# A change to a kernel

A Trainium2 kernel in raw Bass. Each change is traced through the code before it is run; then its result is given, and at the end why.

## The inputs

From the reference program:

~~~python
kernel_name = 'mk_adj_preln_d4_adj_512_fc15c1'
~~~

The reference program's inputs, by name, type and shape:

~~~text
x: float32 [64, 256, 512]
adj: float32 [64, 256, 256]
L0_gnn_W: float32 [512, 512]
L0_gnn_a: float32 [1024, 1]
L1_gnn_kernel: float32 [512, 512]
L1_gnn_bias: float32 [512]
L2_gnn_kernel: float32 [512, 512]
L3_gnn_W: float32 [512, 1024]
~~~

## The kernel

This version passes the check below. Parts that the changes do not touch are left out, as marked.

~~~python
from contextlib import ExitStack
import concourse.bass as bass
from concourse import mybir
F32 = mybir.dt.float32
F32R = mybir.dt.float32r
ALU = mybir.AluOpType
ACT = mybir.ActivationFunctionType
AX = mybir.AxisListType
P = 128
LAYERS = 4
STREAMS = 4
MASKED = -9000000000000000.0
SLOPE = 0.2
LN_EPS = 1e-5
DEG_EPS = 1e-6
class Schedule:
    def __init__(self, graphs):
        self.graphs = graphs
        self.turns = graphs // STREAMS
        self.rounds = LAYERS * self.turns + STREAMS - 1
        self.steps = STREAMS * self.rounds
        self.span = STREAMS * LAYERS
        self.first, self.last = -3, self.steps
        self.loop_at = self.span + STREAMS
        whole = next(k for k in range(self.span, self.steps) if not self.valid(k))
        self.loops = (whole - 3 - self.loop_at) // self.span
    def valid(self, k):
        s, r = k % STREAMS, k // STREAMS
        return 0 <= k < self.steps and 0 <= r - s < LAYERS * self.turns
    def layer(self, k):
        return (k // STREAMS - k % STREAMS) % LAYERS if self.valid(k) else None
    def graph(self, k):
        s, r = k % STREAMS, k // STREAMS
        return STREAMS * ((r - s) // LAYERS) + s
    def count(self, k, layers=range(LAYERS)):
        return sum(self.layer(i) in layers for i in range(k + 1) if self.valid(i))
class Step:
    def __init__(self, plan, k, turn):
        self.plan, self.k, self.turn = plan, k, turn
        self.valid, self.layer = plan.valid(k), plan.layer(k)
        self.stream = k % STREAMS
        self.odd = k % 2
        self.g0 = plan.graph(k) if self.valid else None
# ... lines 44 to 52 left out
    def graph(self, ahead=0):
        g = self.g0 + ahead
        return g if self.turn is None else g + STREAMS * self.turn
    def done(self, back=0, layers=range(LAYERS), per=1, part=None):
        def value_at(k):
            k -= back
            if part is None:
                return per * self.plan.count(k, layers)
            return per * self.plan.count(k - 1, layers) + (part + 1 if self.plan.layer(k) in layers else 0)
        return self.affine(value_at)
    def done_by_last(self, layer, per=1):
        def value_at(k):
            before = [i for i in range(k) if self.plan.layer(i) == layer]
            return per * self.plan.count(before[-1]) if before else 0
        return self.affine(value_at)
def gnn_kernel(nc, x, adj, adj_t, w_all, w0_t, a_cols, bias, out):
    G, N, F = x.shape
    NT = N // P
    FT = F // P
    HALF = FT // NT
    plan = Schedule(G)
    L0, L1, L2, L3 = (0,), (1,), (2,), (3,)
    NW = 5
    DOTS = 2 * NT
    with ExitStack() as ctx:
        def sb(name, shape, dt=F32):
            return ctx.enter_context(nc.sbuf_tensor(name, shape, dt))
        def sem(name):
            return ctx.enter_context(nc.semaphore(name))
        w_hi = sb("w_hi", [P, NW, FT, F], F32R)
        w_lo = sb("w_lo", [P, NW, FT, F], F32R)
        v_rows = sb("v_rows", [P, 2, F])
        bias_rows = sb("bias_rows", [P, F])
        ident = sb("ident", [P, P])
        minus_half, ones, ln_eps, minus_one = (sb(n, [P, NT]) for n in ("minus_half", "ones", "ln_eps", "minus_one"))
        carrier = sb("carrier", [P, 1])
        a_sb = sb("a_sb", [P, 2, FT])
        xs = sb("xs", [P, STREAMS, NT, F])
        a_raw = sb("a_raw", [P, STREAMS, NT, N])
        a_hi = sb("a_hi", [P, STREAMS, NT, N], F32R)
# ... lines 93 to 98 left out
        x_in = sb("x_in", [P, 2, NT, F])
        a_rows = sb("a_rows", [P, NT, N])
# ... lines 101 to 106 left out
        t_mean = sb("t_mean", [P, FT, N])
        ht_hi = sb("ht_hi", [P, FT, N], F32R)
        ht_lo = sb("ht_lo", [P, FT, N], F32R)
        recip_rows = sb("recip_rows", [P, N])
        act_out = sb("act_out", [P, 2, NT, F])
        scores = sb("scores", [P, NT, N])
        mask_add = sb("mask_add", [P, NT, N])
# ... lines 114 to 128 left out
        T = ctx.enter_context(nc.psum_tensor("T", [P, FT, N], F32))
        O = ctx.enter_context(nc.psum_tensor("O", [P, 2, NT, F], F32))
        X = ctx.enter_context(nc.psum_tensor("X", [P, 2, F], F32))
        wh_rows = X[:, 0, 0:N]
        recip_psum = X[:, 0, 0:N]
        stage = [xs[:, NT * b:NT * b + NT].rearrange("p s n f -> p (s n) f") for b in range(2)]
        stage_in = [sem(f"stage_in{b}") for b in range(2)]
        consts_in = sem("consts_in")
        x_loaded = [sem(f"x_loaded{b}") for b in range(2)]
        a_loaded = [sem(f"a_loaded{s}") for s in range(STREAMS)]
        rows_loaded = sem("rows_loaded")
        out_stored = [sem(f"out_stored{b}") for b in range(2)]
        w_hi_ready, w_lo_ready = sem("w_hi_ready"), sem("w_lo_ready")
        v_psum_ready, v_ready = sem("v_psum_ready"), sem("v_ready")
        ident_zero, ident_ready, columns_ready = sem("ident_zero"), sem("ident_ready"), sem("columns_ready")
        t_ready, o_ready = sem("t_ready"), sem("o_ready")
        wh_rows_ready, recip_psum_ready, ht_psum_ready = sem("wh_rows_ready"), sem("recip_psum_ready"), sem("ht_psum_ready")
# ... lines 146 to 153 left out
        wh_ready, mask_ready, scores_ready, masked_ready, neg_ready, exp_ready, s_rec_ready, p_hi_ready, p_lo_ready = (
            sem("wh_ready"), sem("mask_ready"), sem("scores_ready"), sem("masked_ready"), sem("neg_ready"),
            sem("exp_ready"), sem("s_rec_ready"), sem("p_hi_ready"), sem("p_lo_ready"))
        t_hi_ready, t_lo_ready, t_mean_ready, recip_rows_ready, ht_hi_ready, ht_lo_ready = (
            sem("t_hi_ready"), sem("t_lo_ready"), sem("t_mean_ready"), sem("recip_rows_ready"),
            sem("ht_hi_ready"), sem("ht_lo_ready"))
        exp_out_ready, elu_neg_ready, affine_ready, relu_ready, dve_finished, elu_ready = (
            sem("exp_out_ready"), sem("elu_neg_ready"), sem("affine_ready"), sem("relu_ready"),
            sem("dve_finished"), sem("elu_ready"))
        def periods(eng):
            for j in range(plan.first, plan.loop_at):
                yield lambda k, j=j: Step(plan, j + k, None)
            with eng.Fori(0, plan.loops) as turn:
                for j in range(plan.loop_at, plan.loop_at + plan.span):
                    yield lambda k, j=j: Step(plan, j + k, turn)
            for j in range(plan.loop_at + plan.span * plan.loops, plan.last + 2):
                yield lambda k, j=j: Step(plan, j + k, None)
        def wait(eng, semaphore, value):
            if isinstance(value, int) and value <= 0:
                return
            eng.wait_ge(semaphore, value)
        def tiles(dram, g):
            return dram[g].rearrange("(m p) f -> p m f", p=P)
        def graph_turn(step, every, ahead=0):
            return step.affine(lambda k: 16 * ((plan.graph(k) + ahead) // every + 1))
        def free_act_out(eng, k):
            wait(eng, elu_ready, k.done(2, layers=L0, per=NT))
            wait(eng, dve_finished, k.done(2, per=NT))
            wait(eng, out_stored[k.odd], k.affine(lambda i: 16 * sum(
                plan.layer(e) == 3 for e in range(i - 1) if e % 2 == i % 2)))
        block = ctx.enter_context(nc.Block())
        @block.sync
        def _(sp):
            w_tiles = [w_all[i].rearrange("(c p) n -> p c n", p=P) for i in range(NW)]
            order = [w0_t.rearrange("(c p) n -> p c n", p=P)] + w_tiles
            sp.dma_start(a_sb[:], a_cols).then_inc(consts_in, 16)
            sp.dma_start(bias_rows[:], bias.partition_broadcast(P)).then_inc(consts_in, 16)
            for n, source in enumerate(order):
                if n == 2:
                    sp.wait_ge(v_psum_ready, 1)
                    for g in range(2):
                        sp.dma_start(x_in[:, g], tiles(x, g)).then_inc(x_loaded[g], 16)
                        sp.dma_start(a_raw[:, g], tiles(adj_t, g)).then_inc(a_loaded[g], 16)
                    sp.dma_start(a_rows[:], tiles(adj, 0)).then_inc(rows_loaded, 16)
                elif n > 2:
                    sp.wait_ge(w_lo_ready, n - 2)
                sp.dma_start(stage[n % 2], source).then_inc(stage_in[n % 2], 16)
            for s in range(2, STREAMS):
                sp.dma_start(a_raw[:, s], tiles(adj_t, s)).then_inc(a_loaded[s], 16)
            for step in periods(sp):
                done = step(-1)
                if done.layer == 3:
                    sp.wait_ge(dve_finished, done.done(per=NT))
                    sp.dma_start(tiles(out, done.graph()), act_out[:, done.odd]).then_inc(out_stored[done.stream % 2], 16)
                if done.layer == 0 and done.g0 + 2 < G:
                    sp.wait_ge(dve_finished, done.done(per=NT))
                    sp.dma_start(x_in[:, done.stream % 2], tiles(x, done.graph(2))).then_inc(x_loaded[done.stream % 2], 16)
                att = step(2)
                if att.layer == 0 and att.g0 + 1 < G:
                    sp.wait_ge(deg_ready, att.done(layers=L0))
                    sp.dma_start(a_rows[:], tiles(adj, att.graph(1))).then_inc(rows_loaded, 16)
                pre = step(3)
                if pre.layer == 2 and pre.g0 + STREAMS < G:
                    sp.wait_ge(a_lo_ready, pre.done(layers=L2))
                    sp.dma_start(a_raw[:, pre.stream], tiles(adj_t, pre.graph(STREAMS))).then_inc(a_loaded[pre.stream], 16)
            for b in range(2):
                sp.wait_ge(out_stored[b], 16 * (G // 2))
        @block.tensor
        def _(pe):
            def product(psum, pairs):
                last = None
                for n, (s_hi, s_lo, m_hi, m_lo) in enumerate(pairs):
                    for i, (s, m) in enumerate(((s_hi, m_hi), (s_hi, m_lo), (s_lo, m_hi))):
                        last = nc.tensor.matmul(psum, s, m, start=(n == 0 and i == 0),
                                                stop=(n == len(pairs) - 1 and i == 2))
                return last
            pe.wait_ge(consts_in, 32)
            pe.wait_ge(stage_in[0], 16)
            for v in range(2):
                for c in range(FT):
                    last = nc.tensor.matmul(X[:, v], a_sb[:, v, c:c + 1].to_broadcast([P, P]), stage[0][:, c],
                                            start=(c == 0), stop=(c == FT - 1))
            last.then_inc(v_psum_ready, 1)
            pe.wait_ge(ident_ready, 1)
            pe.wait_ge(v_ready, 1)
            pe.wait_ge(w_hi_ready, NW)
            pe.wait_ge(w_lo_ready, NW)
            def transpose_h(k, half):
                for f in range(HALF * half, HALF * half + HALF):
                    for m in range(NT):
                        c = (f % HALF) * N + m * P
                        last = nc.tensor.transpose(X[:, 1 - half, c:c + P], h[:, k.odd, m, f * P:f * P + P], ident[:])
                last.then_inc(ht_psum_ready, 1)
            def gather(k):
                if k.layer == 3:
                    wait(pe, deg_recip_ready, k.done(layers=L0))
                    wait(pe, scores_ready, k.done(layers=L0, per=NT))
                    wait(pe, ht_lo_ready, k.done(1, layers=L3, per=2))
                    for m in range(NT):
                        last = nc.tensor.transpose(recip_psum[:, m * P:m * P + P],
                                                   deg_recip[:, k.stream, m:m + 1].to_broadcast([P, P]), ident[:])
                    last.then_inc(recip_psum_ready, 1)
                    wait(pe, h_ready, k.done(per=NT))
                    transpose_h(k, 0)
                wait(pe, h_hi_ready, k.done(per=NT))
                wait(pe, h_lo_ready, k.done(per=NT))
                if k.layer == 0:
                    wait(pe, p_lo_ready, k.done(layers=L0, per=NT))
                    m_hi, m_lo = p_hi, p_lo
                else:
                    m_hi, m_lo = a_hi[:, k.stream], a_lo[:, k.stream]
                if k.layer == 1:
                    wait(pe, ah_hi_ready, k.done(layers=L1, per=2))
                    wait(pe, ah_lo_ready, k.done(layers=L1, per=2))
                if k.layer == 2:
                    wait(pe, a_hi_ready, k.done(layers=L2))
                    wait(pe, a_lo_ready, k.done(layers=L2))
                for b in range(2):
                    wait(pe, t_lo_ready, k.done(1, per=2, part=b))
                    for f in range(HALF * b, HALF * b + HALF):
                        c = slice(f * P, f * P + P)
                        last = product(T[:, f], [(h_hi[:, k.odd, m, c], h_lo[:, k.odd, m, c], m_hi[:, m], m_lo[:, m])
                                                 for m in range(NT)])
                    last.then_inc(t_ready, 1)
                if k.layer == 3:
                    wait(pe, recip_rows_ready, k.done(layers=L3))
                    transpose_h(k, 1)
            def spread_scores(k):
                wait(pe, wh_ready, k.done(layers=L0, per=DOTS))
                wait(pe, scores_ready, k.done(1, layers=L0, per=NT))
                wait(pe, ht_lo_ready, k.done(1, layers=L3, per=2))
                for m in range(NT):
                    last = nc.tensor.transpose(wh_rows[:, m * P:m * P + P],
                                               wh[:, k.g0 % 2, 0, m:m + 1].to_broadcast([P, P]), ident[:])
                last.then_inc(wh_rows_ready, 1)
            def project(k):
                for n in range(NT):
                    c = slice(n * P, n * P + P)
                    wait(pe, dve_finished, k.done(2, per=NT, part=n))
                    pairs = []
                    if k.layer == 3:
                        if n == 0:
                            wait(pe, ht_hi_ready, k.done(layers=L3, per=2))
                            wait(pe, ht_lo_ready, k.done(layers=L3, per=2))
                        pairs += [(ht_hi[:, f, c], ht_lo[:, f, c], w_hi[:, 3, f], w_lo[:, 3, f]) for f in range(FT)]
                    if n == 0:
                        wait(pe, t_hi_ready, k.done(per=2))
                        wait(pe, t_lo_ready, k.done(per=2))
                    w = {0: 0, 1: 1, 2: 2, 3: 4}[k.layer]
                    pairs += [(t_hi[:, k.odd, f, c], t_lo[:, k.odd, f, c], w_hi[:, w, f], w_lo[:, w, f]) for f in range(FT)]
                    product(O[:, k.odd, n], pairs).then_inc(o_ready, 1)
            for step in periods(pe):
                if step(1).valid:
                    gather(step(1))
                if step(2).layer == 0:
                    spread_scores(step(2))
                if step(0).valid:
                    project(step(0))
        def flat_blocks(t):
            flat = t.rearrange("p m n -> p (m n)")
            diag = t.rearrange("p m (b c) -> p (m b) c", b=NT)[:, 0:NT * NT:NT + 1]
            return diag, flat[:, P:NT * N - P]
        @block.scalar
        def _(act):
            for n in range(NW):
                b = (n + 1) % 2
                act.wait_ge(stage_in[b], 16 * ((n + 1) // 2 + 1))
                nc.scalar.copy(w_hi[:, n], stage[b]).then_inc(w_hi_ready, 1)
            def finish(k):
                if k.layer == 0:
                    for n in range(NT):
                        wait(act, o_ready, k.done(per=NT, part=n))
                        if n == 0:
                            free_act_out(act, k)
                        nc.scalar.activation(act_out[:, k.odd, n], O[:, k.odd, n], ACT.Exp).then_inc(exp_out_ready, 1)
                    for n in range(NT):
                        wait(act, exp_out_ready, k.done(layers=L0, per=NT, part=n))
                        nc.scalar.activation(act_out[:, k.odd, n], act_out[:, k.odd, n], ACT.Relu, bias=1.0,
                                             scale=-1.0).then_inc(elu_neg_ready, 1)
                if k.layer == 2:
                    for n in range(NT):
                        wait(act, o_ready, k.done(per=NT, part=n))
                        if n == 0:
                            free_act_out(act, k)
                            wait(act, row_mask_ready, k.done(layers=L2))
                        nc.scalar.activation(act_out[:, k.odd, n], O[:, k.odd, n], ACT.Relu,
                                             scale=row_mask[:, k.stream, n:n + 1]).then_inc(relu_ready, 1)
            def gather(k):
                wait(act, o_ready, k.done(2, per=NT))
                if k.layer == 3:
                    wait(act, recip_psum_ready, k.done(layers=L3))
                    wait(act, t_mean_ready, k.done(1, layers=L3, per=2))
                    nc.scalar.copy(recip_rows[:], recip_psum).then_inc(recip_rows_ready, 1)
                    for b in range(2):
                        wait(act, t_mean_ready, k.done(layers=L3, per=2, part=b))
                        c = slice(HALF * b, HALF * b + HALF)
                        nc.scalar.copy(t_hi[:, k.odd, c], t_mean[:, c]).then_inc(t_hi_ready, 1)
                    wait(act, o_ready, k.done_by_last(3, per=NT))
                    for half in range(2):
                        wait(act, ht_psum_ready, k.done(layers=L3, per=2, part=half))
                        nc.scalar.copy(ht_hi[:, HALF * half:HALF * half + HALF],
                                       X[:, 1 - half].rearrange("p (f n) -> p f n", f=HALF)).then_inc(ht_hi_ready, 1)
                    return
                for b in range(2):
                    wait(act, t_ready, k.done(per=2, part=b))
                    c = slice(HALF * b, HALF * b + HALF)
                    nc.scalar.copy(t_hi[:, k.odd, c], T[:, c]).then_inc(t_hi_ready, 1)
# ... lines 361 to 365 left out
            def prepare(k):
                if k.layer == 1:
                    diag, rest = flat_blocks(a_hi[:, k.stream])
                    raw_diag, raw_rest = flat_blocks(a_raw[:, k.stream])
                    wait(act, t_ready, k.done(8, per=2))
                    wait(act, a_loaded[k.stream], graph_turn(k, STREAMS))
                    nc.scalar.copy(rest, raw_rest).then_inc(ah_hi_ready, 1)
                    wait(act, diag_ready, k.done(layers=L1))
                    nc.scalar.copy(diag, a_diag[:]).then_inc(ah_hi_ready, 1)
                if k.layer == 2:
                    diag, _ = flat_blocks(a_hi[:, k.stream])
                    raw_diag, _ = flat_blocks(a_raw[:, k.stream])
                    wait(act, t_ready, k.done(4, per=2))
                    nc.scalar.copy(diag, raw_diag).then_inc(a_hi_ready, 1)
                wait(act, ln_ready, k.done())
                wait(act, h_lo_ready, k.done(2, per=NT))
                wait(act, wh_ready, k.done(2, layers=L0, per=DOTS))
                wait(act, ht_psum_ready, k.done(2, layers=L3, per=2))
                wait(act, t_ready, k.done(2, per=2))
                source = x_in[:, k.g0 % 2] if k.layer == 0 else xs[:, k.stream]
                for m in range(NT):
                    scale, shift = ln_scale[:, k.odd, m:m + 1], ln_bias[:, k.odd, m:m + 1]
                    total = h_sum[:, k.stream, m:m + 1] if k.layer == 2 else None
                    nc.scalar.activation(h[:, k.odd, m], source[:, m], ACT.Relu, bias=shift, scale=scale,
                                         accum_out=total).then_inc(h_ready, 1)
                    nc.scalar.activation(h_hi[:, k.odd, m], source[:, m], ACT.Relu, bias=shift,
                                         scale=scale).then_inc(h_hi_ready, 1)
            for step in periods(act):
                if step(-1).valid:
                    finish(step(-1))
                if step(1).valid:
                    gather(step(1))
                if step(2).layer == 0:
                    exps(step(2))
                if step(3).valid:
                    prepare(step(3))
        @block.vector
        def _(dve):
            for n in range(NW):
                b = (n + 1) % 2
                dve.wait_ge(w_hi_ready, n + 1)
                nc.vector.tensor_tensor(w_lo[:, n], stage[b], w_hi[:, n].bitcast(F32), ALU.subtract).then_inc(w_lo_ready, 1)
                if n == 0:
                    dve.wait_ge(v_psum_ready, 1)
                    nc.vector.tensor_copy(v_rows[:], X[:]).then_inc(v_ready, 1)
            def add_mask(k):
                wait(dve, wh_ready, k.done(layers=L0, per=DOTS))
                wait(dve, a_loaded[k.stream], graph_turn(k, STREAMS))
                nc.vector.tensor_scalar(mask_add[:], a_raw[:, k.stream], 0.5, MASKED, ALU.is_le,
                                        ALU.mult).then_inc(mask_ready, 1)
            def finish(k):
                if k.layer in (1, 3):
                    free_act_out(dve, k)
                for n in range(NT):
                    here, psum, state = act_out[:, k.odd, n], O[:, k.odd, n], xs[:, k.stream, n]
                    if k.layer != 2:
                        wait(dve, o_ready, k.done(per=NT, part=n))
                    if k.layer == 0:
                        wait(dve, exp_out_ready, k.done(layers=L0, per=NT, part=n))
                        nc.vector.scalar_tensor_tensor(state, psum, 0.0, x_in[:, k.g0 % 2, n], ALU.max,
                                                       ALU.add).then_inc(dve_finished, 1)
                    if k.layer == 1:
                        nc.vector.scalar_tensor_tensor(here, psum, deg_rsqrt[:, k.stream, n:n + 1], bias_rows[:],
                                                       ALU.mult, ALU.add).then_inc(affine_ready, 1)
                    if k.layer == 2:
                        wait(dve, relu_ready, k.done(layers=L2, per=NT, part=n))
                        nc.vector.tensor_tensor(state, here, state, ALU.add).then_inc(dve_finished, 1)
                    if k.layer == 3:
                        nc.vector.scalar_tensor_tensor(here, psum, 0.0, state, ALU.max, ALU.add).then_inc(dve_finished, 1)
                if k.layer == 1:
                    for n in range(NT):
                        wait(dve, affine_ready, k.done(layers=L1, per=NT, part=n))
                        nc.vector.scalar_tensor_tensor(xs[:, k.stream, n], act_out[:, k.odd, n], 0.0,
                                                       xs[:, k.stream, n], ALU.max, ALU.add).then_inc(dve_finished, 1)
# ... lines 440 to 450 left out
            def softmax_parts(k):
# ... lines 452 to 455 left out
                for m in range(NT):
                    nc.vector.tensor_scalar(p_hi[:, m], scores[:, m], s_rec[:, m:m + 1], None,
                                            ALU.mult).then_inc(p_hi_ready, 1)
                for m in range(NT):
                    wait(dve, p_hi_ready, k.done(layers=L0, per=NT, part=m))
                    nc.vector.scalar_tensor_tensor(p_lo[:, m], scores[:, m], s_rec[:, m:m + 1],
                                                   p_hi[:, m].bitcast(F32), ALU.mult, ALU.subtract).then_inc(p_lo_ready, 1)
            def gather(k):
                if k.layer == 3:
                    wait(dve, recip_rows_ready, k.done(layers=L3))
                    wait(dve, t_hi_ready, k.done(1, per=2))
                    for b in range(2):
                        c = slice(HALF * b, HALF * b + HALF)
                        wait(dve, t_ready, k.done(per=2, part=b))
                        nc.vector.tensor_tensor(t_mean[:, c], T[:, c], recip_rows[:].unsqueeze(1).to_broadcast([P, HALF, N]),
                                                ALU.mult).then_inc(t_mean_ready, 1)
                for b in range(2):
                    c = slice(HALF * b, HALF * b + HALF)
                    whole = t_mean if k.layer == 3 else T
                    wait(dve, t_hi_ready, k.done(per=2, part=b))
                    nc.vector.tensor_tensor(t_lo[:, k.odd, c], whole[:, c], t_hi[:, k.odd, c].bitcast(F32),
                                            ALU.subtract).then_inc(t_lo_ready, 1)
                if k.layer == 3:
                    for half in range(2):
                        transposed(k, half)
            def transposed(k, half):
                c = slice(HALF * half, HALF * half + HALF)
                wait(dve, ht_hi_ready, k.done(layers=L3, per=2, part=half))
                nc.vector.tensor_tensor(ht_lo[:, c], X[:, 1 - half].rearrange("p (f n) -> p f n", f=HALF),
                                        ht_hi[:, c].bitcast(F32), ALU.subtract).then_inc(ht_lo_ready, 1)
            def degrees(k):
                wait(dve, rows_loaded, k.affine(lambda i: 16 * (plan.graph(i) + 1)))
                nc.vector.tensor_reduce(deg[:, k.stream], a_rows[:], AX.X, ALU.add).then_inc(deg_ready, 1)
                wait(dve, deg_ready, k.done(layers=L0))
                nc.vector.tensor_scalar(deg_floor[:, k.stream], deg[:, k.stream], DEG_EPS, None,
                                        ALU.max).then_inc(deg_floor_ready, 1)
                wait(dve, deg_floor_ready, k.done(layers=L0))
                nc.vector.reciprocal(deg_recip[:, k.stream], deg_floor[:, k.stream]).then_inc(deg_recip_ready, 1)
            def statistics(k):
                if k.layer == 0:
                    source = x_in[:, k.g0 % 2]
                    wait(dve, x_loaded[k.g0 % 2], graph_turn(k, 2))
                else:
                    source = xs[:, k.stream]
                    if k.layer == 1:
                        wait(dve, elu_ready, k.done(4, layers=L0, per=NT))
                    else:
                        wait(dve, dve_finished, k.done(4, per=NT))
                wait(dve, ln_ready, k.done(2))
                for m in range(NT):
                    nc.vector.bn_stats(ln_stats[:, k.odd, m], source[:, m]).then_inc(stats_ready, 1)
                wait(dve, stats_ready, k.done(per=NT))
                nc.vector.memset(carrier[:], 0.0)
                for m in range(NT):
                    nc.vector.bn_aggr(ln_mv[:, k.odd, m], ln_stats[:, k.odd, m]).then_inc(mv_ready, 1)
            def prepare(k):
# ... lines 512 to 531 left out
                if k.layer == 0:
                    for m in range(NT):
                        wait(dve, h_ready, k.done(per=NT, part=m))
                        for v in range(2):
                            n = 2 * m + v
                            wait(dve, wh_ready, k.done(layers=L0, per=DOTS, part=n - 2) if n >= 2
                                 else k.done(1, layers=L0, per=DOTS))
                            nc.vector.tensor_tensor_reduce(
                                out=(scores, mask_add)[v][:].rearrange("p m n -> p (m n)"), in0=h[:, k.odd, m],
                                in1=v_rows[:, v], scale=1.0, scalar=0.0, op0=ALU.mult, op1=ALU.add,
                                accum_out=wh[:, k.g0 % 2, v, m:m + 1]).then_inc(wh_ready, 1)
            for step in periods(dve):
                if step(2).layer == 0:
                    add_mask(step(2))
                if step(-1).valid:
                    finish(step(-1))
# ... lines 548 to 551 left out
                if step(2).layer == 0:
                    softmax_parts(step(2))
                    degrees(step(2))
                if step(3).valid:
                    statistics(step(3))
                    prepare(step(3))
        @block.gpsimd
        def _(pool):
            nc.gpsimd.memset(ident[:], 0.0).then_inc(ident_zero, 1)
            for tile, value in ((minus_half, -0.5), (ones, 1.0), (ln_eps, LN_EPS), (minus_one, -1.0)):
                nc.gpsimd.memset(tile[:], value).then_inc(columns_ready, 1)
            pool.wait_ge(ident_zero, 1)
            nc.gpsimd.affine_select(out=ident[:], in_=ident[:], compare_op=ALU.not_equal, fill=1.0, base=0,
                                    pattern=[[-1, P]], channel_multiplier=1).then_inc(ident_ready, 1)
            pool.wait_ge(columns_ready, 4)
            def finish(k):
                if k.layer == 0:
                    for n in range(NT):
                        wait(pool, dve_finished, k.done(per=NT, part=n))
                        wait(pool, elu_neg_ready, k.done(layers=L0, per=NT, part=n))
                        nc.gpsimd.tensor_tensor(xs[:, k.stream, n], xs[:, k.stream, n], act_out[:, k.odd, n],
                                                ALU.subtract).then_inc(elu_ready, 1)
            def degrees(k):
                wait(pool, deg_ready, k.done(layers=L0))
                nc.gpsimd.tensor_tensor(deg_one[:, k.stream], deg[:, k.stream], ones[:], ALU.add).then_inc(deg_one_ready, 1)
                wait(pool, deg_one_ready, k.done(layers=L0))
                nc.gpsimd.tensor_tensor(deg_rsqrt[:, k.stream], deg_one[:, k.stream], minus_half[:],
                                        ALU.pow).then_inc(deg_rsqrt_ready, 1)
            def prepare(k):
                b = k.odd
                wait(pool, h_ready, k.done(2, per=NT))
                wait(pool, h_hi_ready, k.done(2, per=NT))
                wait(pool, mv_ready, k.done(per=NT))
                nc.gpsimd.tensor_tensor(ln_var[:, b], ln_mv[:, b, :, 1], ln_eps[:], ALU.add).then_inc(ln_part, 1)
                wait(pool, ln_part, k.done(per=3, part=0))
                scale = ln_rstd[:, b] if k.layer == 1 else ln_scale[:, b]
                nc.gpsimd.tensor_tensor(scale, ln_var[:, b], minus_half[:], ALU.pow).then_inc(ln_part, 1)
                wait(pool, ln_part, k.done(per=3, part=1))
                if k.layer == 1:
                    wait(pool, deg_rsqrt_ready, k.done(layers=L0))
                    nc.gpsimd.tensor_tensor(ln_scale[:, b], ln_rstd[:, b], deg_rsqrt[:, k.stream],
                                            ALU.mult).then_inc(ln_scaled, 1)
                    wait(pool, ln_scaled, k.done(layers=L1))
                nc.gpsimd.tensor_tensor(ln_ms[:, b], ln_mv[:, b, :, 0], ln_scale[:, b], ALU.mult).then_inc(ln_part, 1)
                wait(pool, ln_part, k.done(per=3, part=2))
                nc.gpsimd.tensor_tensor(ln_bias[:, b], ln_ms[:, b], minus_one[:], ALU.mult).then_inc(ln_ready, 1)
                for m in range(NT):
                    wait(pool, h_ready, k.done(per=NT, part=m))
                    wait(pool, h_hi_ready, k.done(per=NT, part=m))
                    wait(pool, t_ready, k.done(2, per=2))
                    nc.gpsimd.tensor_tensor(h_lo[:, b, m], h[:, b, m], h_hi[:, b, m].bitcast(F32),
                                            ALU.subtract).then_inc(h_lo_ready, 1)
            for step in periods(pool):
                if step(-1).valid:
                    finish(step(-1))
                if step(2).layer == 0:
                    degrees(step(2))
                if step(3).valid:
                    prepare(step(3))
def kernel(x, adj, L0_gnn_W, L0_gnn_a, L1_gnn_kernel, L1_gnn_bias, L2_gnn_kernel, L3_gnn_W):
    import numpy as np
    import concourse.bacc as bacc
    from concourse.bass_utils import run_bass_kernel_spmd
    x, adj = np.asarray(x), np.asarray(adj)
    w3_t = np.asarray(L3_gnn_W).T
    f = x.shape[-1]
    arrays = {
        "x": np.ascontiguousarray(x),
        "adj": np.ascontiguousarray(adj),
        "adj_t": np.ascontiguousarray(adj.transpose(0, 2, 1)),
        "w_all": np.ascontiguousarray(np.stack([np.asarray(L0_gnn_W), np.asarray(L1_gnn_kernel),
                                                np.asarray(L2_gnn_kernel), w3_t[:f], w3_t[f:]])),
        "w0_t": np.ascontiguousarray(np.asarray(L0_gnn_W).T),
        "a_cols": np.ascontiguousarray(np.asarray(L0_gnn_a).reshape(2, f // 128, 128).transpose(2, 0, 1)),
        "bias": np.ascontiguousarray(np.asarray(L1_gnn_bias)),
    }
    nc = bacc.Bacc("TRN2", target_bir_lowering=False, num_devices=1)
    aps = {n: nc.dram_tensor(n, a.shape, F32, kind="ExternalInput").ap() for n, a in arrays.items()}
    out = nc.dram_tensor("out", x.shape, F32, kind="ExternalOutput").ap()
    gnn_kernel(nc, out=out, **aps)
# ... lines 632 to 634 left out
~~~

## The check

Each version is built for the chip and then run in the instruction-level simulator with its race detector on. The run must end, and the outputs must be finite and agree with the reference within bounds. A version can fail by a data race, a semaphore race, a deadlock, NaN or inf, wrong values, a read of memory that it has not written, or a refusal by the build. The simulator fills memory that was never written with NaN and refuses most reads of bytes that still belong to an earlier tile.

## Change 1, to the kernel above

~~~diff
--- before.py
+++ after.py
@@ -13,6 +13,7 @@
 SLOPE = 0.2
 LN_EPS = 1e-5
 DEG_EPS = 1e-6
+WEIGHTS = 5
 class Schedule:
     def __init__(self, graphs):
         self.graphs = graphs
@@ -65,28 +66,33 @@
             before = [i for i in range(k) if self.plan.layer(i) == layer]
             return per * self.plan.count(before[-1]) if before else 0
         return self.affine(value_at)
-def gnn_kernel(nc, x, adj, adj_t, w_all, w0_t, a_cols, bias, out):
+class Period:
+    def __init__(self, plan, j, turn):
+        self.plan, self.j, self.turn = plan, j, turn
+        self.half = j + 3 if 0 <= j + 3 < 2 * WEIGHTS else None
+    def __call__(self, n):
+        return Step(self.plan, self.j + n, self.turn)
+def gnn_kernel(nc, x, adj, adj_t, w_all, a_vecs, bias, out):
     G, N, F = x.shape
     NT = N // P
     FT = F // P
     HALF = FT // NT
     plan = Schedule(G)
-    L0, L1, L2, L3 = (0,), (1,), (2,), (3,)
-    NW = 5
+    L0, L1, L2, L3, L012 = (0,), (1,), (2,), (3,), (0, 1, 2)
     DOTS = 2 * NT
     with ExitStack() as ctx:
         def sb(name, shape, dt=F32):
             return ctx.enter_context(nc.sbuf_tensor(name, shape, dt))
         def sem(name):
             return ctx.enter_context(nc.semaphore(name))
-        w_hi = sb("w_hi", [P, NW, FT, F], F32R)
-        w_lo = sb("w_lo", [P, NW, FT, F], F32R)
+        w_hi = sb("w_hi", [P, WEIGHTS, FT, F], F32R)
+        w_lo = sb("w_lo", [P, WEIGHTS, FT, F], F32R)
         v_rows = sb("v_rows", [P, 2, F])
         bias_rows = sb("bias_rows", [P, F])
         ident = sb("ident", [P, P])
         minus_half, ones, ln_eps, minus_one = (sb(n, [P, NT]) for n in ("minus_half", "ones", "ln_eps", "minus_one"))
         carrier = sb("carrier", [P, 1])
-        a_sb = sb("a_sb", [P, 2, FT])
+        v_cols = sb("v_cols", [P, 2, FT])
         xs = sb("xs", [P, STREAMS, NT, F])
         a_raw = sb("a_raw", [P, STREAMS, NT, N])
         a_hi = sb("a_hi", [P, STREAMS, NT, N], F32R)
@@ -131,15 +137,17 @@
         X = ctx.enter_context(nc.psum_tensor("X", [P, 2, F], F32))
         wh_rows = X[:, 0, 0:N]
         recip_psum = X[:, 0, 0:N]
-        stage = [xs[:, NT * b:NT * b + NT].rearrange("p s n f -> p (s n) f") for b in range(2)]
-        stage_in = [sem(f"stage_in{b}") for b in range(2)]
+        stage = [xs[:, 2], xs[:, 3], t_mean[:].rearrange("p (c f) n -> p c (f n)", c=HALF)]
+        def half_weight(i):
+            return i // 2, slice(HALF * (i % 2), HALF * (i % 2) + HALF)
+        stage_in = [sem(f"stage_in{b}") for b in range(len(stage))]
         consts_in = sem("consts_in")
         x_loaded = [sem(f"x_loaded{b}") for b in range(2)]
         a_loaded = [sem(f"a_loaded{s}") for s in range(STREAMS)]
         rows_loaded = sem("rows_loaded")
         out_stored = [sem(f"out_stored{b}") for b in range(2)]
         w_hi_ready, w_lo_ready = sem("w_hi_ready"), sem("w_lo_ready")
-        v_psum_ready, v_ready = sem("v_psum_ready"), sem("v_ready")
+        v_cols_ready, v_psum_ready, v_ready = sem("v_cols_ready"), sem("v_psum_ready"), sem("v_ready")
         ident_zero, ident_ready, columns_ready = sem("ident_zero"), sem("ident_ready"), sem("columns_ready")
         t_ready, o_ready = sem("t_ready"), sem("o_ready")
         wh_rows_ready, recip_psum_ready, ht_psum_ready = sem("wh_rows_ready"), sem("recip_psum_ready"), sem("ht_psum_ready")
@@ -154,20 +162,20 @@
         wh_ready, mask_ready, scores_ready, masked_ready, neg_ready, exp_ready, s_rec_ready, p_hi_ready, p_lo_ready = (
             sem("wh_ready"), sem("mask_ready"), sem("scores_ready"), sem("masked_ready"), sem("neg_ready"),
             sem("exp_ready"), sem("s_rec_ready"), sem("p_hi_ready"), sem("p_lo_ready"))
-        t_hi_ready, t_lo_ready, t_mean_ready, recip_rows_ready, ht_hi_ready, ht_lo_ready = (
-            sem("t_hi_ready"), sem("t_lo_ready"), sem("t_mean_ready"), sem("recip_rows_ready"),
+        t_hi_ready, t_lo_ready, mean_lo_ready, t_mean_ready, recip_rows_ready, ht_hi_ready, ht_lo_ready = (
+            sem("t_hi_ready"), sem("t_lo_ready"), sem("mean_lo_ready"), sem("t_mean_ready"), sem("recip_rows_ready"),
             sem("ht_hi_ready"), sem("ht_lo_ready"))
         exp_out_ready, elu_neg_ready, affine_ready, relu_ready, dve_finished, elu_ready = (
             sem("exp_out_ready"), sem("elu_neg_ready"), sem("affine_ready"), sem("relu_ready"),
             sem("dve_finished"), sem("elu_ready"))
         def periods(eng):
             for j in range(plan.first, plan.loop_at):
-                yield lambda k, j=j: Step(plan, j + k, None)
+                yield Period(plan, j, None)
             with eng.Fori(0, plan.loops) as turn:
                 for j in range(plan.loop_at, plan.loop_at + plan.span):
-                    yield lambda k, j=j: Step(plan, j + k, turn)
+                    yield Period(plan, j, turn)
             for j in range(plan.loop_at + plan.span * plan.loops, plan.last + 2):
-                yield lambda k, j=j: Step(plan, j + k, None)
+                yield Period(plan, j, None)
         def wait(eng, semaphore, value):
             if isinstance(value, int) and value <= 0:
                 return
@@ -184,23 +192,27 @@
         block = ctx.enter_context(nc.Block())
         @block.sync
         def _(sp):
-            w_tiles = [w_all[i].rearrange("(c p) n -> p c n", p=P) for i in range(NW)]
-            order = [w0_t.rearrange("(c p) n -> p c n", p=P)] + w_tiles
-            sp.dma_start(a_sb[:], a_cols).then_inc(consts_in, 16)
+            def load_half(i):
+                w, c = half_weight(i)
+                b = i % len(stage)
+                if i >= len(stage):
+                    sp.wait_ge(w_lo_ready, i - len(stage) + 1)
+                sp.dma_start(stage[b], w_all[w].rearrange("(c p) n -> p c n", p=P)[:, c]).then_inc(stage_in[b], 16)
+            sp.dma_start(v_rows[:].rearrange("p v n -> p (v n)"),
+                         a_vecs.rearrange("v n -> (v n)").partition_broadcast(P)).then_inc(consts_in, 16)
+            load_half(0)
+            load_half(1)
+            for g in range(2):
+                sp.dma_start(x_in[:, g], tiles(x, g)).then_inc(x_loaded[g], 16)
+                sp.dma_start(a_raw[:, g], tiles(adj_t, g)).then_inc(a_loaded[g], 16)
+            sp.dma_start(a_rows[:], tiles(adj, 0)).then_inc(rows_loaded, 16)
             sp.dma_start(bias_rows[:], bias.partition_broadcast(P)).then_inc(consts_in, 16)
-            for n, source in enumerate(order):
-                if n == 2:
-                    sp.wait_ge(v_psum_ready, 1)
-                    for g in range(2):
-                        sp.dma_start(x_in[:, g], tiles(x, g)).then_inc(x_loaded[g], 16)
-                        sp.dma_start(a_raw[:, g], tiles(adj_t, g)).then_inc(a_loaded[g], 16)
-                    sp.dma_start(a_rows[:], tiles(adj, 0)).then_inc(rows_loaded, 16)
-                elif n > 2:
-                    sp.wait_ge(w_lo_ready, n - 2)
-                sp.dma_start(stage[n % 2], source).then_inc(stage_in[n % 2], 16)
+            load_half(2)
             for s in range(2, STREAMS):
                 sp.dma_start(a_raw[:, s], tiles(adj_t, s)).then_inc(a_loaded[s], 16)
             for step in periods(sp):
+                if step.half is not None and step.half > 2:
+                    load_half(step.half)
                 done = step(-1)
                 if done.layer == 3:
                     sp.wait_ge(dve_finished, done.done(per=NT))
@@ -227,17 +239,13 @@
                         last = nc.tensor.matmul(psum, s, m, start=(n == 0 and i == 0),
                                                 stop=(n == len(pairs) - 1 and i == 2))
                 return last
-            pe.wait_ge(consts_in, 32)
-            pe.wait_ge(stage_in[0], 16)
+            pe.wait_ge(ident_ready, 1)
+            pe.wait_ge(v_cols_ready, 2 * FT)
             for v in range(2):
                 for c in range(FT):
-                    last = nc.tensor.matmul(X[:, v], a_sb[:, v, c:c + 1].to_broadcast([P, P]), stage[0][:, c],
-                                            start=(c == 0), stop=(c == FT - 1))
+                    last = nc.tensor.transpose(X[:, v, c * P:c * P + P], v_cols[:, v, c:c + 1].to_broadcast([P, P]), ident[:])
             last.then_inc(v_psum_ready, 1)
-            pe.wait_ge(ident_ready, 1)
             pe.wait_ge(v_ready, 1)
-            pe.wait_ge(w_hi_ready, NW)
-            pe.wait_ge(w_lo_ready, NW)
             def transpose_h(k, half):
                 for f in range(HALF * half, HALF * half + HALF):
                     for m in range(NT):
@@ -269,15 +277,13 @@
                     wait(pe, a_hi_ready, k.done(layers=L2))
                     wait(pe, a_lo_ready, k.done(layers=L2))
                 for b in range(2):
-                    wait(pe, t_lo_ready, k.done(1, per=2, part=b))
+                    wait(pe, t_lo_ready, k.done(1, layers=L012, per=2, part=b))
+                    wait(pe, t_mean_ready, k.done(1, layers=L3, per=2, part=b))
                     for f in range(HALF * b, HALF * b + HALF):
                         c = slice(f * P, f * P + P)
                         last = product(T[:, f], [(h_hi[:, k.odd, m, c], h_lo[:, k.odd, m, c], m_hi[:, m], m_lo[:, m])
                                                  for m in range(NT)])
                     last.then_inc(t_ready, 1)
-                if k.layer == 3:
-                    wait(pe, recip_rows_ready, k.done(layers=L3))
-                    transpose_h(k, 1)
             def spread_scores(k):
                 wait(pe, wh_ready, k.done(layers=L0, per=DOTS))
                 wait(pe, scores_ready, k.done(1, layers=L0, per=NT))
@@ -286,8 +292,14 @@
                     last = nc.tensor.transpose(wh_rows[:, m * P:m * P + P],
                                                wh[:, k.g0 % 2, 0, m:m + 1].to_broadcast([P, P]), ident[:])
                 last.then_inc(wh_rows_ready, 1)
-            def project(k):
+            def project(k, following):
+                w = {0: 0, 1: 1, 2: 2, 3: 4}[k.layer]
+                if k.turn is None:
+                    wait(pe, w_lo_ready, 2 * w + 2)
                 for n in range(NT):
+                    if n == 1 and following.layer == 3:
+                        wait(pe, recip_rows_ready, following.done(layers=L3))
+                        transpose_h(following, 1)
                     c = slice(n * P, n * P + P)
                     wait(pe, dve_finished, k.done(2, per=NT, part=n))
                     pairs = []
@@ -298,8 +310,8 @@
                         pairs += [(ht_hi[:, f, c], ht_lo[:, f, c], w_hi[:, 3, f], w_lo[:, 3, f]) for f in range(FT)]
                     if n == 0:
                         wait(pe, t_hi_ready, k.done(per=2))
-                        wait(pe, t_lo_ready, k.done(per=2))
-                    w = {0: 0, 1: 1, 2: 2, 3: 4}[k.layer]
+                        wait(pe, *((mean_lo_ready, k.done(layers=L3, per=2)) if k.layer == 3 else
+                                   (t_lo_ready, k.done(layers=L012, per=2))))
                     pairs += [(t_hi[:, k.odd, f, c], t_lo[:, k.odd, f, c], w_hi[:, w, f], w_lo[:, w, f]) for f in range(FT)]
                     product(O[:, k.odd, n], pairs).then_inc(o_ready, 1)
             for step in periods(pe):
@@ -308,17 +320,25 @@
                 if step(2).layer == 0:
                     spread_scores(step(2))
                 if step(0).valid:
-                    project(step(0))
+                    project(step(0), step(1))
+                elif step(1).layer == 3:
+                    wait(pe, recip_rows_ready, step(1).done(layers=L3))
+                    transpose_h(step(1), 1)
         def flat_blocks(t):
             flat = t.rearrange("p m n -> p (m n)")
             diag = t.rearrange("p m (b c) -> p (m b) c", b=NT)[:, 0:NT * NT:NT + 1]
             return diag, flat[:, P:NT * N - P]
         @block.scalar
         def _(act):
-            for n in range(NW):
-                b = (n + 1) % 2
-                act.wait_ge(stage_in[b], 16 * ((n + 1) // 2 + 1))
-                nc.scalar.copy(w_hi[:, n], stage[b]).then_inc(w_hi_ready, 1)
+            def split_weight(i):
+                w, c = half_weight(i)
+                b = i % len(stage)
+                act.wait_ge(stage_in[b], 16 * (i // len(stage) + 1))
+                nc.scalar.copy(w_hi[:, w, c], stage[b]).then_inc(w_hi_ready, 1)
+            def spread_recip(k):
+                wait(act, recip_psum_ready, k.done(layers=L3))
+                wait(act, mean_lo_ready, k.done(1, layers=L3, per=2))
+                nc.scalar.copy(recip_rows[:], recip_psum).then_inc(recip_rows_ready, 1)
             def finish(k):
                 if k.layer == 0:
                     for n in range(NT):
@@ -341,9 +361,6 @@
             def gather(k):
                 wait(act, o_ready, k.done(2, per=NT))
                 if k.layer == 3:
-                    wait(act, recip_psum_ready, k.done(layers=L3))
-                    wait(act, t_mean_ready, k.done(1, layers=L3, per=2))
-                    nc.scalar.copy(recip_rows[:], recip_psum).then_inc(recip_rows_ready, 1)
                     for b in range(2):
                         wait(act, t_mean_ready, k.done(layers=L3, per=2, part=b))
                         c = slice(HALF * b, HALF * b + HALF)
@@ -391,23 +408,41 @@
                     nc.scalar.activation(h_hi[:, k.odd, m], source[:, m], ACT.Relu, bias=shift,
                                          scale=scale).then_inc(h_hi_ready, 1)
             for step in periods(act):
+                if step(1).layer == 3:
+                    spread_recip(step(1))
                 if step(-1).valid:
                     finish(step(-1))
+                if step(3).layer == 0:
+                    prepare(step(3))
                 if step(1).valid:
                     gather(step(1))
                 if step(2).layer == 0:
                     exps(step(2))
-                if step(3).valid:
+                if step(3).layer in (1, 2, 3):
                     prepare(step(3))
+                if step.half is not None:
+                    split_weight(step.half)
         @block.vector
         def _(dve):
-            for n in range(NW):
-                b = (n + 1) % 2
-                dve.wait_ge(w_hi_ready, n + 1)
-                nc.vector.tensor_tensor(w_lo[:, n], stage[b], w_hi[:, n].bitcast(F32), ALU.subtract).then_inc(w_lo_ready, 1)
-                if n == 0:
-                    dve.wait_ge(v_psum_ready, 1)
-                    nc.vector.tensor_copy(v_rows[:], X[:]).then_inc(v_ready, 1)
+            def split_weight(i):
+                w, c = half_weight(i)
+                dve.wait_ge(w_hi_ready, i + 1)
+                nc.vector.tensor_tensor(w_lo[:, w, c], stage[i % len(stage)], w_hi[:, w, c].bitcast(F32),
+                                        ALU.subtract).then_inc(w_lo_ready, 1)
+            def weight_vectors():
+                dve.wait_ge(consts_in, 16)
+                for c in range(FT):
+                    dve.wait_ge(stage_in[c // HALF], 16)
+                    for v in range(2):
+                        if c:
+                            dve.wait_ge(v_cols_ready, 2 * c + v - 1)
+                        nc.vector.tensor_tensor_reduce(
+                            out=(scores, mask_add)[v][:].rearrange("p m n -> p (m n)"), in0=stage[c // HALF][:, c % HALF],
+                            in1=v_rows[:, v], scale=1.0, scalar=0.0, op0=ALU.mult, op1=ALU.add,
+                            accum_out=v_cols[:, v, c:c + 1]).then_inc(v_cols_ready, 1)
+                dve.wait_ge(v_psum_ready, 1)
+                nc.vector.tensor_copy(v_rows[:], X[:]).then_inc(v_ready, 1)
+            weight_vectors()
             def add_mask(k):
                 wait(dve, wh_ready, k.done(layers=L0, per=DOTS))
                 wait(dve, a_loaded[k.stream], graph_turn(k, STREAMS))
@@ -416,6 +451,8 @@
             def finish(k):
                 if k.layer in (1, 3):
                     free_act_out(dve, k)
+                if k.layer == 1 and k.turn is None:
+                    dve.wait_ge(consts_in, 32)
                 for n in range(NT):
                     here, psum, state = act_out[:, k.odd, n], O[:, k.odd, n], xs[:, k.stream, n]
                     if k.layer != 2:
@@ -463,7 +500,7 @@
             def gather(k):
                 if k.layer == 3:
                     wait(dve, recip_rows_ready, k.done(layers=L3))
-                    wait(dve, t_hi_ready, k.done(1, per=2))
+                    wait(dve, mean_lo_ready, k.done(1, layers=L3, per=2))
                     for b in range(2):
                         c = slice(HALF * b, HALF * b + HALF)
                         wait(dve, t_ready, k.done(per=2, part=b))
@@ -474,7 +511,7 @@
                     whole = t_mean if k.layer == 3 else T
                     wait(dve, t_hi_ready, k.done(per=2, part=b))
                     nc.vector.tensor_tensor(t_lo[:, k.odd, c], whole[:, c], t_hi[:, k.odd, c].bitcast(F32),
-                                            ALU.subtract).then_inc(t_lo_ready, 1)
+                                            ALU.subtract).then_inc(mean_lo_ready if k.layer == 3 else t_lo_ready, 1)
                 if k.layer == 3:
                     for half in range(2):
                         transposed(k, half)
@@ -541,6 +578,8 @@
                                 in1=v_rows[:, v], scale=1.0, scalar=0.0, op0=ALU.mult, op1=ALU.add,
                                 accum_out=wh[:, k.g0 % 2, v, m:m + 1]).then_inc(wh_ready, 1)
             for step in periods(dve):
+                if step(3).layer == 0:
+                    statistics(step(3))
                 if step(2).layer == 0:
                     add_mask(step(2))
                 if step(-1).valid:
@@ -552,9 +591,12 @@
                 if step(2).layer == 0:
                     softmax_parts(step(2))
                     degrees(step(2))
+                if step(3).layer in (1, 2, 3):
+                    statistics(step(3))
                 if step(3).valid:
-                    statistics(step(3))
                     prepare(step(3))
+                if step.half is not None:
+                    split_weight(step.half)
         @block.gpsimd
         def _(pool):
             nc.gpsimd.memset(ident[:], 0.0).then_inc(ident_zero, 1)
@@ -621,8 +663,7 @@
         "adj_t": np.ascontiguousarray(adj.transpose(0, 2, 1)),
         "w_all": np.ascontiguousarray(np.stack([np.asarray(L0_gnn_W), np.asarray(L1_gnn_kernel),
                                                 np.asarray(L2_gnn_kernel), w3_t[:f], w3_t[f:]])),
-        "w0_t": np.ascontiguousarray(np.asarray(L0_gnn_W).T),
-        "a_cols": np.ascontiguousarray(np.asarray(L0_gnn_a).reshape(2, f // 128, 128).transpose(2, 0, 1)),
+        "a_vecs": np.ascontiguousarray(np.asarray(L0_gnn_a).reshape(2, f)),
         "bias": np.ascontiguousarray(np.asarray(L1_gnn_bias)),
     }
     nc = bacc.Bacc("TRN2", target_bir_lowering=False, num_devices=1)
~~~

### Trace

1. The hunks in order.
- `WEIGHTS`, `Period`: new `half = j + 3` for ten half weights. The `periods` yields change to match.
- Signature and SBUF: `a_sb`, `w0_t` and `a_cols` go; `v_cols` and `a_vecs` come.
- `stage`: three slots, `xs[:, 2]`, `xs[:, 3]` and `t_mean`. `stage_in` has three semaphores.
- Semaphores: `v_cols_ready` and `mean_lo_ready` added.
- SP: preamble reordered. `consts_in` is incremented by the `v_rows` load and by the later `bias_rows` load. Halves 3 to 9 load inside the periods.
- PE: weight vectors by transposes into X. The T reuse wait is split over `t_lo_ready` and `t_mean_ready`. The second `transpose_h` moves into `project`.
- ACT: `split_weight`, `spread_recip`; layer-0 `prepare` moves ahead of `gather` and `exps`.
- DVE: `split_weight`, `weight_vectors`, a `consts_in` wait of 32 in `finish`; layer-0 `statistics` moves to the front.
- Host: `a_vecs` is `[2, f]`. The Pool program is untouched.

2. Shapes. `scores` viewed flat must match a row of F, and `flat_blocks` fits NT=2, N=256, F=512, giving FT=4, HALF=2. `xs[:, 2]` is [128, 2, 512]. `t_mean` [128, 4, 256] rearranged with c=2 is [128, 2, 512]. A half weight is [128, 2, 512]. All agree.

3. Do staged weights collide with state? Half i is split in period j=i-3, so the last is i=9 at j=6. Stream 2 is first valid at k=10 and stream 3 at k=15, so their `xs` writes come in `finish` at j=11 and j=16. `t_mean` is first written for k=12, the first layer 3, at j=11. Half 3 reuses slot 0 after `w_lo_ready` >= 1; half 9 after >= 7. DVE waits `w_hi_ready` before each subtract, so both readers are covered. It closes on `sp.wait_ge(w_lo_ready, i - len(stage) + 1)`.

4. Are weights ready for PE? Layer 0 at k=0 waits for 2, layer 1 at k=4 for 4, layer 2 at k=8 for 6, layer 3 at k=12 for 10. DVE reaches these counts at j=-2, 0, 2 and 6. In the loop (`turn` set) the wait is skipped, but PE has already seen 10 at j=12. Closed by `wait(pe, w_lo_ready, 2 * w + 2)`.

5. Weight vectors. With W0 rows on partitions, the dot with the broadcast `v_rows` gives W0·a in `v_cols[:, v, c]`. The transpose of a broadcast column puts that value along each X row. Scratch reuse waits on `2 * c + v - 1`, the op two back. PE waits for all eight, and DVE waits `v_psum_ready` before overwriting `v_rows`. The values are right.

6. Does `dve.wait_ge(consts_in, 16)` name one DMA? SP issues the `v_rows` load, then halves 0 and 1, five other loads and `bias_rows`, with no wait between. Both constant loads add 16 to `consts_in`. The Trainium skill's DMA page says completion is not FIFO per issuing engine, and that two DMAs in flight on one semaphore can fill the count together. Eight increments from each would pass the wait with `v_rows` partly unwritten. The previous code waited only for 32. This is a possible semaphore race, dependent on whether the transfers overlap and on how the detector treats one queue.

7. The split of `t_lo_ready`. For k-1 in layers 0 to 2, T is last read by the `t_lo` subtract; for layer 3 it is last read by the `t_mean` product. PE waits on exactly those. `recip_rows` is rewritten after `mean_lo_ready` of the preceding layer 3, which follows its `t_mean` products. Closed.

8. Can `spread_scores` overwrite X[:, 0] between the reciprocal transposes and the late `transpose_h(following, 1)`? That needs step(1) in layer 3 and step(2) in layer 0. From k to k+1 the layer drops by one, or stays equal when the stream wraps 3 to 0. After 3 comes 2 or 3, so the pair never occurs. The transpose itself follows `wait(pe, recip_rows_ready, ...)`. Closed.

9. Reordered ACT. Can layer-0 `prepare(step(3))` run before `gather(step(1))` and `exps(step(2))`? It begins with `wait(act, ln_ready, k.done())`, which needs Pool's `prepare` of the same step. Pool's period order is `finish(step(-1))`, `degrees(step(2))` when that is layer 0, then `prepare(step(3))`. So the question is whether step(2) and step(3) are ever both layer 0.

10. Hand run. k=15 has s=3, r=3: (3-3)%4=0. k=16 has s=0, r=4: 4%4=0. A positive number of loop turns needs `whole` at least 39, hence at least three turns of graphs, so k=16 is valid. Period j=13 therefore has step(2)=15 and step(3)=16, both layer 0, with step(1)=14 (s=2, r=3) in layer 1.

11. Period j=13 by engine.
- DVE: `statistics(16)`, `add_mask(15)`, `finish(12)`, left-out calls, `softmax_parts(15)`, `degrees(15)`, `prepare(16)`.
- ACT: `finish(12)` is empty for layer 3, then `prepare(16)`, `gather(14)`, `exps(15)`.
- Pool: `finish(12)` empty, `degrees(15)`, `prepare(16)`.

ACT stops at `ln_ready` for k=16; only Pool `prepare(16)` supplies its last increment. Pool stops first at `wait(pool, deg_ready, k.done(layers=L0))`. Layer-0 steps through 15 are 0, 5, 10 and 15, so the value is 4. The fourth increment is DVE's `tensor_reduce` in `degrees(15)`.

12. Can DVE reach `degrees(15)`? The four left-out lines of its loop are the only place where its defined `gather` can be called, since every other loop line is printed. They stand before `degrees`. `gather(14)` contains `wait(dve, t_hi_ready, k.done(per=2, part=b))`, and ACT increments that in `gather(14)`, after the blocked `prepare(16)`. The cycle is ACT `prepare(16)` -> Pool `degrees(15)` -> DVE `degrees(15)` -> DVE `gather(14)` -> ACT `gather(14)` -> ACT `prepare(16)`. Moving `statistics(16)` forward supplies `mv_ready`, but Pool is stuck before its wait on it.

13. Was the cycle there before? Formerly ACT did `gather(14)` and `exps(15)` before `prepare(16)`, so DVE got through to `degrees(15)`, Pool continued, and `ln_ready` arrived. The ACT move alone closes the ring. The earlier periods with layer-0 step(3), j=-3, 2 and 7, have no layer-0 step(2), so they get through.

14. SP. Halves 3 to 9 wait on `w_lo_ready` values produced three periods earlier, and SP's `deg_ready` and `dve_finished` waits match DVE work of the same period without needing a later load. No second ring there.

15. Ranking. The `consts_in` mix comes earlier in time but is only possible, depending on overlap and detector treatment. The three-engine ring at j=13 holds on every schedule. The forecast is a hang, with a semaphore race as the runner-up.

Verdict before the run: it deadlocks (chance of passing: 3 in 100).

### Result

The version failed with a semaphore race.

~~~text
SemaphoreRace: DVE (I-5131) waits for semaphore $103 consts_in >= 16, which can be met by SP (I-52) (incremented it to 16) and also by SP (I-60) (incremented it to 32): on hardware the wait may pass after either.
~~~

## Trying a fix

Step 6 found it: DVE I-5131 is the wait for `consts_in` ($103) at 16, SP I-52 the `v_rows` load, I-60 the `bias_rows` load reaching 32. Bias needs its own semaphore. Steps 10 to 12 also hold: Pool must run `prepare(16)` before `degrees(15)`.

~~~diff
--- before.py
+++ after.py
@@ -142,5 +142,5 @@
             return i // 2, slice(HALF * (i % 2), HALF * (i % 2) + HALF)
         stage_in = [sem(f"stage_in{b}") for b in range(len(stage))]
-        consts_in = sem("consts_in")
+        consts_in, bias_in = sem("consts_in"), sem("bias_in")
         x_loaded = [sem(f"x_loaded{b}") for b in range(2)]
         a_loaded = [sem(f"a_loaded{s}") for s in range(STREAMS)]
@@ -207,5 +207,5 @@
                 sp.dma_start(a_raw[:, g], tiles(adj_t, g)).then_inc(a_loaded[g], 16)
             sp.dma_start(a_rows[:], tiles(adj, 0)).then_inc(rows_loaded, 16)
-            sp.dma_start(bias_rows[:], bias.partition_broadcast(P)).then_inc(consts_in, 16)
+            sp.dma_start(bias_rows[:], bias.partition_broadcast(P)).then_inc(bias_in, 16)
             load_half(2)
             for s in range(2, STREAMS):
@@ -453,5 +453,5 @@
                     free_act_out(dve, k)
                 if k.layer == 1 and k.turn is None:
-                    dve.wait_ge(consts_in, 32)
+                    dve.wait_ge(bias_in, 16)
                 for n in range(NT):
                     here, psum, state = act_out[:, k.odd, n], O[:, k.odd, n], xs[:, k.stream, n]
@@ -647,8 +647,8 @@
                 if step(-1).valid:
                     finish(step(-1))
+                if step(3).valid:
+                    prepare(step(3))
                 if step(2).layer == 0:
                     degrees(step(2))
-                if step(3).valid:
-                    prepare(step(3))
 def kernel(x, adj, L0_gnn_W, L0_gnn_a, L1_gnn_kernel, L1_gnn_bias, L2_gnn_kernel, L3_gnn_W):
     import numpy as np
~~~

Each constant load now has one semaphore and a full count of 16. Pool's `prepare(16)` needs only `mv_ready` from the early statistics, so ACT gets `ln_ready` and the ring opens. A layer-1 `prepare` never shares a period with layer-0 `degrees`, so its `deg_rsqrt_ready` count still arrives. One more semaphore is small against the 256 on the core, of which some are reserved. Waits in left-out lines, or another race hidden so far, remain the risk; a pass is likely. Chance of passing: 77 in 100.

The patched version passed the check.

The run confirms both edits together, in the simulator and not on a chip. Splitting `consts_in` cures the race and gives up no overlap; the Pool swap was not tested alone and places `degrees` behind `prepare`. "Pool must run `prepare(16)` before `degrees(15)`" is too strong: layer-0 `prepare` behind `gather` and `exps` on ACT would also open the ring. That ring rests on a `gather` call in left-out DVE lines.

## Why change 1 failed

The message shows the fault, and the Trainium skill's DMA page gives the reason: two DMAs in flight on one semaphore can fill a count together. A wait for part of the sum races with an increment that it does not count when that increment is ordered neither after the wait nor after the increments that the wait counted. The old kernel also put two DMAs on `consts_in`, but its only wait was `pe.wait_ge(consts_in, 32)`, the full sum. A chip could be harmed: DVE could read `v_rows` partly unwritten. How often is not run.

The trace in hindsight. Step 15 went wrong. Step 6 had the exact pair, yet step 15 called it "only possible, depending on overlap and detector treatment" and ranked the period 13 ring above it. The printed code showed enough: a partial wait, 16 of 32, with nothing ordering the second load's increments after the wait or after the first load's increments. That holds in every build, and `weight_vectors()` runs before any period, so the checker meets it first.

The ring in steps 9 to 12 recounts correctly and is likely a real second fault, though no run shows it. The patched version lacks it: DVE's early `statistics(step(3))` supplies `mv_ready`, and Pool no longer waits for `deg_ready` before `prepare(16)`.

Step 13 listed the earlier periods with a layer-0 step(3) as j=-3, 2 and 7. It missed j=12, where step(3) is k=15; step(2) is then k=14 in layer 1, so the conclusion stands.

To carry over. When a wait on a semaphore shared by several DMAs counts only part of the sum, check that each increment outside the count is ordered after the wait or after the increments that the wait counts. If it is ordered after neither, rank the semaphore race ahead of a hang that comes later in the program.
